# A change to a kernel

A Trainium2 kernel in raw Bass. Each change is traced through the code before it is run; then its result is given, and at the end why.

## The inputs

The reference program's inputs, by name, type and shape:

~~~text
x: float32 [8, 128, 256]
ctx_2048: float32 [8, 128, 256]
mask_Bx1x2048_fk1: float32 [8, 1, 256]
mask_BxS2_bk0: bool [8, 128]
L0_xattn_Wq: float32 [128, 128]
L0_xattn_bq: float32 [128]
L0_xattn_Wk: float32 [128, 128]
L0_xattn_bk: float32 [128]
L0_xattn_Wv: float32 [128, 128]
L0_xattn_bv: float32 [128]
L0_ffn_gate_w: float32 [256, 8]
L0_ffn_gate_b: float32 [8]
L0_ffn_w1: float32 [8, 256, 1024]
L0_ffn_b1: float32 [8, 1024]
L0_ffn_w2: float32 [8, 1024, 256]
L0_ffn_b2: float32 [8, 256]
L1_xattn_context_lens: int32 [1]
L1_xattn_Wq: float32 [256, 256]
L1_xattn_bq: float32 [256]
L1_xattn_gq: float32 [256]
L1_xattn_Wk: float32 [256, 256]
L1_xattn_bk: float32 [256]
L1_xattn_gk: float32 [256]
L1_xattn_Wv: float32 [256, 256]
L1_xattn_bv: float32 [256]
L1_xattn_Wk_img: float32 [256, 256]
L1_xattn_bk_img: float32 [256]
L1_xattn_gk_img: float32 [256]
L1_xattn_Wv_img: float32 [256, 256]
L1_xattn_bv_img: float32 [256]
L1_xattn_Wo: float32 [256, 256]
L1_xattn_bo: float32 [256]
L1_ffn_W1: float32 [1024, 256]
L1_ffn_b1: float32 [1024]
L1_ffn_W2: float32 [256, 1024]
L1_ffn_b2: float32 [256]
L1_ffn_s_act1: float32 [1]
L1_ffn_s_act2: float32 [1]
L2_xattn_Wq: float32 [256, 2048]
L2_xattn_Wk: float32 [256, 2048]
L2_xattn_Wv: float32 [256, 2048]
L2_xattn_Wo: float32 [2048, 256]
L2_ffn_W: float32 [256, 256]
L2_ffn_b: float32 [256]
L2_ffn_lora_A: float32 [8, 16, 256]
L2_ffn_lora_B: float32 [8, 256, 16]
L2_ffn_gate_w: float32 [8, 256]
L2_ffn_gate_b: float32 [8]
L3_ffn_attn_norm_w: float32 [256]
L3_ffn_q_w: float32 [2048, 256]
L3_ffn_k_w: float32 [512, 256]
L3_ffn_v_w: float32 [512, 256]
L3_ffn_o_w: float32 [256, 2048]
L3_ffn_q_norm_w: float32 [128]
L3_ffn_k_norm_w: float32 [128]
L3_ffn_ffn_norm_w: float32 [256]
L3_ffn_gate_w: float32 [8, 256]
L3_ffn_wg: float32 [8, 176, 256]
L3_ffn_wu: float32 [8, 176, 256]
L3_ffn_wd: float32 [8, 256, 176]
~~~

## The kernel

This version passes the check below. Parts that the changes do not touch are left out, as marked.

~~~python
from contextlib import ExitStack
import numpy as np
import concourse.bass as bass
from concourse import mybir
F32 = mybir.dt.float32
BF16 = mybir.dt.bfloat16
U8 = mybir.dt.uint8
U32 = mybir.dt.uint32
I32 = mybir.dt.int32
ALU = mybir.AluOpType
ACT = mybir.ActivationFunctionType
AX = mybir.AxisListType
B, T, D = 8, 128, 256
# ... lines 14 to 44 left out
def build(nc, x, ctx, ctxT, mask, maskT, kvmask, a_wqT, a_wkT, a_wvT, a_bq, a_bk, a_bv, a_sel,
# ... lines 46 to 50 left out
    with ex:
# ... lines 52 to 55 left out
        P = ex.enter_context(nc.psum_tensor("P", [128, 8, 512], F32))
# ... lines 57 to 915 left out
        def before(n, k=1, j=None):
# ... lines 917 to 939 left out
        after = Arena(big3)
        after.at = ar3.at
# ... lines 942 to 1257 left out
        def s23_dve(dve):
# ... lines 1259 to 1294 left out
            def divide(h):
                n, c = divmod(h, 2)
                dve.wait_ge(c_pv, h + 1)
                dve.reciprocal(c_rzt[:, c, :], P[:, 6, c * D + T:c * D + 2 * T]).then_inc(c_rz, 1)
                dve.wait_ge(c_rz, h + 1)
                if n > 0:
                    dve.wait_ge(c_y, n)
                dve.tensor_tensor(c_OT[:, c, :], P[:, 6, c * D:c * D + T], c_rzt[:, c, :], ALU.mult).then_inc(c_o, 1)
# ... lines 1303 to 1336 left out
            for w in WINDOWS:
# ... lines 1338 to 1342 left out
                if odd and 0 <= w - 1 < HALVES:
                    divide(w - 1)
# ... lines 1345 to 1358 left out
                else:
                    if 0 <= k - 2 < B:
                        quantise(k - 2, 0)
                    if 0 <= w < HALVES:
                        divide(w)
# ... lines 1364 to 1485 left out
        NM = 4 * B
        LAST = NM - 1
        h_pq, h_pkv, h_qt, h_kt, h_s, h_t, h_pv, h_y, i_lg, i_lt, i_up, i_dn = pe_again = (
            a_qk, a_p1, a_p2, a_pv, a_v, a_mt, a_ot, c_pj, c_tr, c_s, c_t, c_pv)
        (h_tab, h_h2, h_r1, h_qrd, h_k1, h_k2, h_krd, h_vs, h_max, h_bias, h_rz, h_pn, h_oT, h_hid, h_x,
# ... lines 1491 to 1493 left out
        h_qss, h_kss, h_qT, h_kT, h_exp, h_PT, h_yss, i_lgT, i_sl, h_s0 = act_again = (
# ... lines 1495 to 1553 left out
        def s47_pe(pe, last_rows):
# ... lines 1555 to 1671 left out
            def keys(b):
# ... lines 1673 to 1678 left out
                t.then_inc(h_pkv, 1)
            def values(b):
# ... lines 1681 to 1684 left out
                t.then_inc(h_pkv, 1)
            def queries(m):
                b, g = divmod(m, 4)
                if m > 0:
                    pe.wait_ge(h_qss, m)
                    pe.wait_ge(h_r1, m)
# ... lines 1691 to 1695 left out
                t.then_inc(h_pq, 1)
# ... lines 1697 to 1700 left out
            def turn_keys(b):
                pe.wait_ge(h_krd, b + 1)
                turn(1, h_kr, h_kt)
            def turn_queries(m):
                pe.wait_ge(h_qrd, m + 1)
# ... lines 1706 to 1848 left out
        def turn_normalised(pe, b):
            for k in range(KD):
                t = pe.transpose(P[:, 6, k * 128:k * 128 + 128], XN[:, b, k * 128:k * 128 + 128], idf[:, :])
            t.then_inc(tb_pe, 1)
        def logits_normalised(pe, b):
            for k in range(KD):
                t = pe.matmul(P[:, 6, D + NE * b:D + NE * b + NE], XNT[:, k, b * T:b * T + T], i_gs[:, k, :],
                              start=(k == 0), stop=(k == KD - 1))
            return t
        def copy_normalised(act, b):
            act.wait_ge(tb_pe, 7 * B + b + 1)
            act.activation(XNT[:, :, b * T:b * T + T], P[:, 6, 0:D].rearrange("p (k t) -> p k t", k=KD),
                           ACT.Copy).then_inc(tb_ev, 1)
        def s47_act(act, last_rows):
            copy_rows23, relu = last_rows
            def copy_qk4(m):
                act.wait_ge(e_qk, m + 1)
                if m > 0:
                    act.wait_ge(e_s, m)
                act.activation(e_q.rearrange("p j t -> p (j t)"), P[:, 0, :], ACT.Copy)
                act.activation(e_k.rearrange("p j t -> p (j t)"), P[:, 1, :], ACT.Copy).then_inc(e_qkT, 1)
            def exps4(m):
                act.wait_ge(e_bias, m + 1)
                if m >= 2:
                    act.wait_ge(e_t, m - 1)
                for j in range(4):
                    t = act.activation(e_p[m % 2][:, j, :], P[:, 3 + m % 2, j * T:j * T + T], ACT.Exp,
                                       bias=e_bi[m % 2][:, j:j + 1], scale=SCALE, accum_out=e_z[m % 2][:, j:j + 1])
                t.then_inc(e_exp, 1)
            def copy_probs4(m):
                act.wait_ge(e_t, m + 1)
                if m > 0:
                    act.wait_ge(e_pv, m)
                act.activation(e_pt.rearrange("p j t -> p (j t)"), P[:, 5, :], ACT.Copy).then_inc(e_PT, 1)
            def copy_rows(what, b):
                act.wait_ge(tb_pe, TB_AT[what, b])
                act.activation(XNT[:, :, b * T:b * T + T], P[:, 6, 0:D].rearrange("p (k t) -> p k t", k=KD),
                               ACT.Copy).then_inc(tb_ev, 1)
            def exps_memory(G):
                if row_at(G, 9) is not None:
                    b = row_at(G, 9)
                    act.wait_ge(m_max, b + 1)
                    if b > 0:
                        act.wait_ge(m_tr, b)
                    act.activation(m_t, m_s, ACT.Exp, bias=m_mx, accum_out=m_z).then_inc(m_exp, 1)
            def first(G):
                if row_at(G, 12) is not None:
                    copy_rows("grouped", row_at(G, 12))
                if row_at(G, 6) is not None:
                    b = row_at(G, 6)
                    act.wait_ge(f_g, 9 * b + 2)
                    act.activation(ge[:, b, :], ge[:, b, :], ACT.Exp).then_inc(f_ex, 1)
                if row_at(G, 11) is not None:
                    b = row_at(G, 11)
                    act.wait_ge(xn_ready, XN_AT["memory", b])
                    if b >= 2:
                        act.wait_ge(tb_pe, TB_AT["grouped", b - 2])
                    act.activation(H2[b % 2], XN[:, b, :], ACT.Square, accum_out=h_ss[:, b:b + 1]).then_inc(h_s0, 1)
            def second(G):
                if row_at(G, 5) is not None:
                    copy_rows("lora", row_at(G, 5))
                elif row_at(G, 7) is not None:
                    b = row_at(G, 7)
                    act.wait_ge(f_t, b + 1)
                    if b > 0:
                        act.wait_ge(f_y, b)
                    act.activation(f_xaT, P[:, 6, 0:128], ACT.Copy).then_inc(f_T, 1)
                elif row_at(G, 8) is not None:
                    copy_rows("memory", row_at(G, 8))
                elif row_at(G, 10) is not None:
                    b = row_at(G, 10)
                    act.wait_ge(m_tr, b + 1)
                    if b > 0:
                        act.wait_ge(m_y, b)
                    act.activation(m_pt, P[:, 6, 0:T], ACT.Copy).then_inc(m_T, 1)
            def squares(bank, junk, out, done):
                for j in range(4):
                    t = act.activation(junk[:, j, :], P[:, bank, j * T:j * T + T], ACT.Square, accum_out=out[:, j:j + 1])
                t.then_inc(done, 1)
            def query_squares(m):
                act.wait_ge(h_pq, m + 1)
                if m > 0:
                    act.wait_ge(h_qss, m)
                if m >= 4:
                    act.wait_ge(h_rqs, m - 3)
                squares(0, h_jq, h_qs[:, m % 4, :], h_qss)
            def key_squares(b):
                act.wait_ge(h_pkv, 2 * b + 1)
                if b > 0:
                    act.wait_ge(h_rks, b)
                if b > 1:
                    act.wait_ge(h_yss, b - 1)
                squares(1, h_jk, h_ks, h_kss)
            def copy_keys(b):
                act.wait_ge(h_kt, b + 1)
                act.activation(h_kTs.rearrange("p j t -> p (j t)"), P[:, 1, :], ACT.Copy).then_inc(h_kT, 1)
            def copy_queries(m):
                act.wait_ge(h_qt, m + 1)
                act.activation(h_qTs.rearrange("p j t -> p (j t)"), P[:, 3, :], ACT.Copy).then_inc(h_qT, 1)
            def exps(m):
                act.wait_ge(h_bias, m + 1)
                if m >= 2:
                    act.wait_ge(h_t, m - 1)
                for j in range(4):
                    t = act.activation(h_pr[m % 2][:, j, :], P[:, 4 - 2 * (m % 2), j * T:j * T + T], ACT.Exp,
                                       bias=h_bi[m % 2][:, j:j + 1], scale=h_rq[:, m % 4, j:j + 1],
                                       accum_out=h_z[m % 2][:, j:j + 1])
                t.then_inc(h_exp, 1)
            def copy_probs(m):
                act.wait_ge(h_t, m + 1)
                if m > 0:
                    act.wait_ge(h_pv, m)
                act.activation(h_pts.rearrange("p j t -> p (j t)"), P[:, 5, :], ACT.Copy).then_inc(h_PT, 1)
            def out_squares(b):
                act.wait_ge(h_hid, b + 1)
                act.wait_ge(h_kss, min(b + 2, B))
                act.activation(h_jk[:, 0:2, :].rearrange("p j t -> p (j t)"), h_hh, ACT.Square,
                               accum_out=h_ys).then_inc(h_yss, 1)
            copy_qk4(0)
            relu(B - 2, 0)
            copy_qk4(1)
            exps4(0)
            for m in range(NM):
                if m == CLEAR:
                    again(act, act_again)
                exps_memory(m)
                if m + 1 < NM:
                    exps4(m + 1)
                copy_probs4(m)
                first(m)
                if m + 2 < NM:
                    copy_qk4(m + 2)
                if m == LAST - 1:
                    key_squares(0)
                    query_squares(0)
                if m == LAST:
                    copy_keys(0)
                    copy_queries(0)
                    query_squares(1)
                second(m)
                if m == 0:
                    copy_rows23(B, 7)
                    relu(B - 2, 1)
                if m in (1, 2):
                    relu(B - 1, m - 1)
                if m == 4:
                    act.wait_ge(tb_pe, 4 * B)
                    for i in range(B - FED):
                        act.activation(XNT[:, :, (FED + i) * T:(FED + i) * T + T],
                                       P[:, 6, i * D:i * D + D].rearrange("p (k t) -> p k t", k=KD),
                                       ACT.Copy).then_inc(tb_ev, 1)
            exps(0)
            copy_queries(1)
            query_squares(2)
            for m in range(NM):
                b, g = divmod(m, 4)
                if m - 1 in AHEAD:
                    copy_normalised(act, AHEAD[m - 1])
                exps_memory(NM + m)
                copy_probs(m)
                if m + 1 < NM:
                    exps(m + 1)
                first(NM + m)
                second(NM + m)
                if m + 3 < NM:
                    query_squares(m + 3)
# ... lines 2015 to 2023 left out
        def s47_dve(dve, last_rows):
# ... lines 2025 to 2088 left out
                dve.scalar_tensor_tensor(out=comb[:, b, :], in0=comb[:, b, :], scalar=1.5, in1=ge[:, b, :],
                                         op0=ALU.is_lt, op1=ALU.mult).then_inc(f_g, 1)
                dve.wait_ge(f_g, n + 6)
                dve.tensor_reduce(gm[:, 1, b:b + 1], comb[:, b, :], AX.X, ALU.add).then_inc(f_g, 1)
                dve.wait_ge(f_g, n + 7)
                dve.reciprocal(gm[:, 3, b:b + 1], gm[:, 1, b:b + 1]).then_inc(f_g, 1)
                dve.wait_ge(f_g, n + 8)
                dve.tensor_scalar(comb[:, b, :], comb[:, b, :], gm[:, 3, b:b + 1], None, ALU.mult).then_inc(f_g, 1)
                dve.wait_ge(f_g, n + 9)
                if b > 0:
                    dve.wait_ge(f_t, b)
                dve.tensor_tensor(f_xc.rearrange("p (e r) -> p e r", e=NE), f_XA.rearrange("p (e r) -> p e r", e=NE),
                                  comb[:, b, :].rearrange("p (e a) -> p e a", a=1).broadcast_to([128, NE, 16]),
                                  ALU.mult).then_inc(f_c, 1)
            def early(G):
                for what, at in (("full", 5), ("lora", 8), ("memory", 11)):
                    if row_at(G, at) is not None:
                        b = row_at(G, at)
                        i = LN_AT[what, b]
                        ln_apply(dve, LN_FIRST + 4 * B + i, i % 2, b)
                if row_at(G, 6) is not None:
                    choose(row_at(G, 6))
            def middle(G):
                if row_at(G, 6) is not None:
                    weights(row_at(G, 6))
                elif row_at(G, 9) is not None:
                    b = row_at(G, 9)
                    dve.wait_ge(m_exp, b + 1)
                    dve.reciprocal(m_r, m_z).then_inc(m_rz, 1)
                    dve.wait_ge(m_rz, b + 1)
                    dve.tensor_tensor(m_r, m_r, m_val[:, b:b + 1], ALU.mult).then_inc(m_rv, 1)
                    dve.wait_ge(m_rv, b + 1)
                    dve.tensor_scalar(m_t, m_t, m_r, None, ALU.mult).then_inc(m_pn, 1)
                if row_at(G, 11) is not None:
                    b = row_at(G, 11)
                    dve.wait_ge(h_r0, b + 1)
                    dve.scalar_tensor_tensor(out=H2[b % 2], in0=XN[:, b, :], scalar=h_sr[:, b:b + 1], in1=h_an,
                                             op0=ALU.mult, op1=ALU.mult).then_inc(h_h2, 1)
            def late(G):
                if row_at(G, 4) is not None:
                    b = row_at(G, 4)
                    dve.wait_ge(e_y, b + 1)
                    dve.tensor_tensor(X[:, b, :], X[:, b, :], P[:, 7, 0:D], ALU.add).then_inc(e_x, 1)
                    means("full", b, (e_x, b + 1))
                if row_at(G, 5) is not None:
                    b = row_at(G, 5)
                    dve.wait_ge(f_pj, b + 1)
                    dve.tensor_tensor(f_tmp, P[:, 6, 0:D], f_bs[:, 0:D], ALU.add)
                    dve.tensor_tensor(f_XA, P[:, 6, D:D + 128], f_bs[:, D:D + 128], ALU.add)
                    dve.tensor_tensor(LG[:, b, :], P[:, 6, D + 128:NF], f_bs[:, D + 128:NF], ALU.add).then_inc(f_one, 1)
                    dve.wait_ge(f_one, b + 1)
                    dve.tensor_tensor(X[:, b, :], X[:, b, :], f_tmp, ALU.add).then_inc(f_x1, 1)
                if row_at(G, 7) is not None:
                    b = row_at(G, 7)
                    dve.wait_ge(f_y, b + 1)
                    dve.wait_ge(f_x1, b + 1)
                    dve.tensor_tensor(X[:, b, :], X[:, b, :], P[:, 6, 0:D], ALU.add).then_inc(f_x2, 1)
                    means("lora", b, (f_x2, b + 1))
                if row_at(G, 8) is not None:
                    b = row_at(G, 8)
                    dve.wait_ge(m_sc, b + 1)
                    if b > 0:
                        dve.wait_ge(m_exp, b)
                    dve.scalar_tensor_tensor(out=m_s, in0=P[:, 6, 0:T], scalar=1.0 / 16.0,
                                             in1=m_mul[:, b * T:b * T + T], op0=ALU.mult, op1=ALU.mult).then_inc(m_a, 1)
                    dve.wait_ge(m_a, b + 1)
                    dve.tensor_tensor(m_s, m_s, m_add[:, b * T:b * T + T], ALU.add).then_inc(m_b, 1)
                    dve.wait_ge(m_b, b + 1)
                    dve.tensor_reduce(m_mx, m_s, AX.X, ALU.max, negate=True).then_inc(m_max, 1)
                if row_at(G, 10) is not None:
                    b = row_at(G, 10)
                    dve.wait_ge(m_y, b + 1)
                    dve.tensor_tensor(X[:, b, :], X[:, b, :], P[:, 6, 0:D], ALU.add).then_inc(m_x, 1)
                    means("memory", b, (m_x, b + 1))
            def rotate(bank, C, S, done):
                src = P[:, bank, :].rearrange("p (j d) -> p j d", j=4)
                dve.tensor_tensor(h_t1, src, C.rearrange("p (a d) -> p a d", a=1).broadcast_to([128, 4, 128]), ALU.mult)
                for a in (0, 64):
                    t = dve.tensor_tensor(h_t2[:, :, a:a + 64], src[:, :, 64 - a:128 - a],
                                          S[:, a:a + 64].rearrange("p (a d) -> p a d", a=1).broadcast_to([128, 4, 64]),
# ... lines 2169 to 2175 stand in the diff
                rotate(0, h_Cq, h_Sq, h_r1)
                dve.wait_ge(h_r1, m + 1)
                if m >= 2:
# ... lines 2179 to 2185 stand in the diff
                dve.wait_ge(h_k1, b + 1)
                dve.tensor_tensor(h_t1, h_t1, h_t2, ALU.add).then_inc(h_k2, 1)
                dve.wait_ge(h_k2, b + 1)
                dve.wait_ge(h_rks, b + 1)
                if b > 0:
                    dve.wait_ge(h_kt, b)
                dve.tensor_tensor(h_kr, h_t1, h_rk.rearrange("p (j a) -> p j a", a=1).broadcast_to([128, 4, T]),
                                  ALU.mult).then_inc(h_krd, 1)
            def copy_values(b):
                dve.wait_ge(h_pkv, 2 * b + 2)
                if b >= 2:
                    dve.wait_ge(h_pv, 4 * b - 4)
                dve.tensor_copy(h_V[b % 2], P[:, 1, :]).then_inc(h_vs, 1)
            def maxima(m):
                dve.wait_ge(h_s, m + 1)
                dve.tensor_reduce(h_mx[m % 2], P[:, 4 - 2 * (m % 2), :].rearrange("p (j t) -> p j t", j=4), AX.X,
                                  ALU.max, negate=True).then_inc(h_max, 1)
                dve.wait_ge(h_max, m + 1)
                dve.wait_ge(h_rqs, m + 1)
                dve.tensor_tensor(h_bi[m % 2], h_mx[m % 2], h_rq[:, m % 4, :], ALU.mult).then_inc(h_bias, 1)
            def divide(m):
                dve.wait_ge(h_exp, m + 1)
                dve.reciprocal(h_r[m % 2], h_z[m % 2]).then_inc(h_rz, 1)
                dve.wait_ge(h_rz, m + 1)
                dve.tensor_tensor(h_pr[m % 2], h_pr[m % 2], h_r[m % 2].rearrange("p (j a) -> p j a", a=1)
                                  .broadcast_to([128, 4, T]), ALU.mult).then_inc(h_pn, 1)
            def copy_out(m):
                dve.wait_ge(h_pv, m + 1)
                dve.tensor_copy(h_o.rearrange("p j t -> p (j t)"), P[:, 5, :]).then_inc(h_oT, 1)
            def hidden(b):
                dve.wait_ge(h_y, b + 1)
                if b > 0:
                    dve.wait_ge(h_yss, b)
                dve.tensor_tensor(h_hh, P[:, 7, 0:D], XN[:, b, :], ALU.add).then_inc(h_hid, 1)
                dve.wait_ge(h_hid, b + 1)
                dve.tensor_tensor(X[:, b, :], X[:, b, :], h_hh, ALU.add).then_inc(h_x, 1)
            def normalise(b):
                dve.wait_ge(h_yrs, b + 1)
                dve.scalar_tensor_tensor(out=XN[:, b, :], in0=h_hh, scalar=h_yr, in1=h_fn, op0=ALU.mult,
                                         op1=ALU.mult).then_inc(xn_ready, 1)
            add2(B - 1)
            copy_values4(0)
            feed(B - 3)
            apply("attend", B - 1)
            apply("feed", B - 3)
            maxima4(0)
            divide4(0)
            for m in range(NM):
                if m == CLEAR:
                    again(dve, dve_again)
                if m > 0:
                    copy_out4(m - 1)
                if m + 1 < NM:
                    maxima4(m + 1)
                early(m)
                if m in (2, 4):
                    apply("feed", B - 3 + m // 2)
                if m + 1 < NM:
                    divide4(m + 1)
                if m in (1, 3):
                    feed(B - 2 + m // 2)
                if m + 1 < NM:
                    copy_values4(m + 1)
                if m in (0, 2):
                    for i in range(2):
                        quantise(B - 2 + m // 2, i)
                if m == 5:
                    masks()
                if m == CLEAR + 3:
                    tables()
                middle(m)
                if m == LAST - 1:
                    rotate_keys(0)
                    rotate_queries(0)
                if m == LAST:
                    rotate_queries(1)
                    copy_values(0)
                late(m)
            copy_out4(LAST)
            maxima(0)
            divide(0)
            rotate_queries(2)
            for m in range(NM):
                b, g = divmod(m, 4)
                if m > 0:
                    copy_out(m - 1)
                if b > 0 and g == 0:
                    copy_values(b)
                if m + 1 < NM:
                    maxima(m + 1)
                early(NM + m)
                if b > 0 and g == 1:
                    normalise(b - 1)
                if b + 1 < B and g == 2:
                    rotate_keys(b + 1)
                    divide(m + 1)
                if m + 3 < NM:
                    rotate_queries(m + 3)
                if m + 1 < NM and not (b + 1 < B and g == 2):
                    divide(m + 1)
                middle(NM + m)
                if b > 0 and g == 0:
                    hidden(b - 1)
                late(NM + m)
            copy_out(NM - 1)
            hidden(B - 1)
            normalise(B - 1)
        def s47_pool(pool):
            def row_rms(G):
                b = row_at(G, 11)
                if b is not None:
                    pool.wait_ge(h_s0, b + 1)
                    pool.tensor_scalar(h_sv[:, b:b + 1], h_ss[:, b:b + 1], 1.0 / D, EPS_RMS, ALU.mult, ALU.add).then_inc(
                        h_v0, 1)
                    pool.wait_ge(h_v0, b + 1)
                    pool.tensor_tensor(h_sr[:, b:b + 1], h_sv[:, b:b + 1], mhalf[:, 0:1], ALU.pow).then_inc(h_r0, 1)
            def variance(G):
                for what, at in (("full", 4), ("memory", 10), ("lora", 7)):
                    if row_at(G, at) is not None:
                        i = LN_AT[what, row_at(G, at)]
                        ln_rsqrt(pool, LN_FIRST + 4 * B + i, i % 2)
            def query_rms(m):
                pool.wait_ge(h_qss, m + 1)
                pool.tensor_scalar(h_qv[:, m % 4, :], h_qs[:, m % 4, :], HD * EPS_RMS, None, ALU.add).then_inc(h_qve, 1)
                pool.wait_ge(h_qve, m + 1)
                if m >= 4:
                    pool.wait_ge(h_exp, m - 3)
                pool.tensor_tensor(h_rq[:, m % 4, :], h_qv[:, m % 4, :], mhalf[:, 0:4], ALU.pow).then_inc(h_rqs, 1)
            def key_rms(b):
                pool.wait_ge(h_kss, b + 1)
                pool.tensor_scalar(h_kv, h_ks, 1.0 / HD, EPS_RMS, ALU.mult, ALU.add).then_inc(h_kve, 1)
                pool.wait_ge(h_kve, b + 1)
                if b > 0:
                    pool.wait_ge(h_krd, b)
                pool.tensor_tensor(h_rk, h_kv, mhalf[:, 0:4], ALU.pow).then_inc(h_rks, 1)
            def out_rms(b):
                pool.wait_ge(h_yss, b + 1)
                pool.tensor_scalar(h_yv, h_ys, 1.0 / D, EPS_RMS, ALU.mult, ALU.add).then_inc(h_yve, 1)
                pool.wait_ge(h_yve, b + 1)
                pool.tensor_tensor(h_yr, h_yv, mhalf[:, 0:1], ALU.pow).then_inc(h_yrs, 1)
            for m in range(NM):
                if m == CLEAR:
                    pool.wait_ge(e_pv, m)
                    again(pool, pool_again)
                    pool.wait_ge(e_pv, m + 1)
                row_rms(m)
                if m == LAST - 1:
                    key_rms(0)
                    query_rms(0)
                if m == LAST:
                    query_rms(1)
                variance(m)
            query_rms(2)
            for m in range(NM):
                b, g = divmod(m, 4)
                row_rms(NM + m)
                if m + 3 < NM:
                    query_rms(m + 3)
                if b > 0 and g == 0:
                    out_rms(b - 1)
                if b + 1 < B and g == 0:
                    key_rms(b + 1)
                variance(NM + m)
            out_rms(B - 1)
        NW = 6
        ir1 = Arena(big1)
        ir1.at = 4096
        i_w1 = [ir1.view([128, KD, 2 * I3]) for _ in range(NW)]
        i_w2 = [ir1.view([IC, 2, D]) for _ in range(NW)]
        i_si, i_hs = ([ir1.view([128, I3]) for _ in range(2)] for _ in range(2))
        i_hT = [ir1.view([IC, 2, 128]) for _ in range(2)]
        i_xg = xg + [ir1.view([128, D]) for _ in range(6)]
        i_gs = sm.view([128, KD, NE])
        i_w = [sem("i_w0"), sem("i_w1"), i_z] + b_w
        IW0 = [0] * 3 + [32 * len(range(u, NB, 3)) for u in range(3)]
        i_xs = b_xg + [a_stk[2][0], a_stk[2][1], e_max, e_bias, e_rz, e_pn]
        NG = len(i_xg)
        IXS0 = [16 * len(range(u, NB, 4)) for u in range(4)] + [0] * 6
        i_rank, IRANK0 = b_lg, 0
        i_tr, ITR0 = b_lt, 1
        i_th, ITH0 = b_cT, 1
        i_pos, IPOS0 = d_hs, 2 * B
# ... lines 2368 to 2677 left out
~~~

## The check

Each version is built for the chip and then run in the instruction-level simulator with its race detector on. The run must end, and the outputs must be finite and agree with the reference within bounds. A version can fail by a data race, a semaphore race, a deadlock, NaN or inf, wrong values, a read of memory that it has not written, or a refusal by the build. The simulator fills memory that was never written with NaN and refuses most reads of bytes that still belong to an earlier tile.

## Change 1, to the kernel above

~~~diff
--- before.py
+++ after.py
@@ -2169,7 +2169,7 @@
                                           ALU.mult)
                 t.then_inc(done, 1)
             def rotate_queries(m):
-                dve.wait_ge(h_qss, m + 1)
+                dve.wait_ge(h_pq, m + 1)
                 dve.wait_ge(h_krd, 1 + max(m - 1, 0) // 4)
                 if m > 0:
                     dve.wait_ge(h_qrd, m)
@@ -2179,7 +2179,7 @@
                     dve.wait_ge(h_qt, m - 1)
                 dve.tensor_tensor(h_qr[m % 2], h_t1, h_t2, ALU.add).then_inc(h_qrd, 1)
             def rotate_keys(b):
-                dve.wait_ge(h_kss, b + 1)
+                dve.wait_ge(h_pkv, 2 * b + 1)
                 if b > 0:
                     dve.wait_ge(h_qrd, 4 * b + 1)
                 rotate(1, h_Ck, h_Sk, h_k1)
~~~

### Trace

1. The diff, hunk by hunk.
 - Hunk 1, `rotate_queries(m)`: the DVE wait `h_qss >= m + 1` becomes `h_pq >= m + 1`. It guards the reads of PSUM bank 0 into `h_t1` and `h_t2`.
 - Hunk 2, `rotate_keys(b)`: the DVE wait `h_kss >= b + 1` becomes `h_pkv >= 2 * b + 1`. It guards the reads of PSUM bank 1.
 - No buffer, shape or operand changes.

2. Are the new counts right for the data? PE ends `queries(m)` with `t.then_inc(h_pq, 1)`, so m + 1 means queries 0..m are done. `keys(b)` and `values(b)` each end with `then_inc(h_pkv, 1)`. ACT's `key_squares` uses 2b + 1 for keys and `copy_values` uses 2b + 2. For b = 0 the new wait is 1, for b = 3 it is 7, for b = 7 it is 15. The data is written before DVE reads it.

3. Can a reused semaphore satisfy the new wait early? `h_pq` is `a_qk` and `h_pkv` is `a_p1`, both in `pe_again`. The body of `again` is left out. The first new waits come at m = LAST - 1 = 30. The printed `copy_values` already has DVE wait on `h_pkv`, but one trip later. The order of clear against wait depends on unseen lines, so no finding rests on it. PE supplies the printed increments in program order.

4. Can PE overwrite bank 0 or bank 1 under a reader? `queries(m)` has both `pe.wait_ge(h_qss, m)` and `pe.wait_ge(h_r1, m)`, so the next write to bank 0 follows both readers. For bank 1, `turn_keys` waits `h_krd >= b + 1`. DVE raises `h_krd` after `dve.wait_ge(h_rks, b + 1)`, and Pool raises `h_rks` after `pool.wait_ge(h_kss, b + 1)`. The key transposes therefore still follow the squares. Overwriting is closed.

5. What does the old wait order besides data? ACT's `query_squares(m)` waits `h_pq >= m + 1` and runs four Square activations on `P[:, 0, j * T:j * T + T]`, with `h_qss` on the last. DVE's `rotate(0, ...)` reads `P[:, 0, :]` three times, with `h_r1` on the last. Before the change DVE started after all four squares. Afterwards both engines start from the same PE increment. The Trainium skill's PSUM page says that different engines touching one bank and quadrant at once collide, ScalarE-read with VectorE-read included, with mostly wrong data for the readers. Both reads cover 128 partitions, hence all four quadrants.

6. Does another wait still order the two reads of bank 0? At m = 0, `rotate_queries(0)` waits `h_pq >= 1` and `h_krd >= 1`. The latter leads through `h_rks` to `h_kss >= 1`, which is `key_squares(0)`. ACT issues `key_squares(0)` before `query_squares(0)`, so this gives nothing about the query squares. In the other direction, `query_squares(0)` waits only `h_pq >= 1`. No printed path joins the pair.

7. A middle trip: loop m = 9, query 12. DVE has passed `maxima(10)`, with `h_rqs >= 11`, so queries up to 10 are squared. `rotate_queries(12)` waits `h_pq >= 13`, `h_krd >= 1 + 11 // 4 = 3`, `h_qrd >= 12` and, inside, `h_qt >= 11`. None needs `h_qss >= 13`. ACT's `query_squares(12)` waits `h_pq >= 13`, `h_qss >= 12` and `h_rqs >= 9`, none of which comes from rotation 12. The last query, 31, has the same form at loop m = 28: `h_pq >= 32` on both sides.

8. Bank 1 in `rotate_keys(b)`. At b = 0 ACT's `key_squares(0)` and DVE's `rotate(1, ...)` both start at `h_pkv >= 1`. The wait `h_rks >= b + 1` comes after the rotation's PSUM reads and cannot order them. For b = 1, DVE adds `h_qrd >= 5` and ACT adds `h_rks >= 1`; neither orders the pair. For b = 7, DVE needs `h_qrd >= 29` and ACT `h_rks >= 7` and `h_yss >= 6`, again not each other. This pair comes before the query pair in DVE program order.

9. Could the changed waits close a cycle? PE raises `h_pq` and `h_pkv` before either consumer, and ACT's squares already depended on them. The new waits are implied by the old ones, so they add no dependency that was absent. A deadlock is closed.

10. Other effects: `rotate_keys` still takes `h_rk` only after `h_rks`, and `rotate_queries` uses no squared sum. The printed arithmetic keeps its inputs. Other printed ACT/DVE sharing of a bank is ordered, as with `maxima` and `exps` through `h_bias`.

11. Weighing: the certain fault is the missing order between ACT and DVE reads of PSUM bank 1 at `rotate_keys(0)`, followed by bank 0 at each query. They can be ready together on the same PE increment. Data, overwrite and deadlock checks close; the semaphore clear remains unseen. The remaining doubt is whether two reads are reported; the check counts PSUM bank conflicts among races. The forecast is a bank conflict, met first at bank 1.

Verdict before the run: it fails with a data race (chance of passing: 10 in 100).

### Result

The version failed with a data race.

~~~text
PsumBankConflict: PSUM bank conflict (core 0): DVE READ(P) and the earlier Activation READ(P) both use PSUM bank 1, partitions 0-31, and nothing orders them: the earlier instruction is Activation instruction #929 and engine DVE is only synchronized with Activation instructions through #925.
Prior Instruction I-4148 : ACT Activation out=[dt.float32@big3_set+9344:[[10800, 128], [1, 128]], dt.float32@small_set+4059:[[4400, 128], [1, 1]]] in=[dt.float32@P_set+896:[[4096, 128], [1, 128]], 0, 1, 0] func=ActivationFunctionType.Square  update:S[c_ss]++1
Current Instruction I-7450 : DVE TensorTensor wait:S[a_p1]>=1 out=[dt.float32@big3_set+7424:[[10800, 128], [1, 512]]] in=[dt.float32@P_set+512:[[4096, 128], [1, 512]], dt.float32@big2_set+6168:[[10240, 128], [0, 4], [1, 128]]] op=AluOpType.mult 
~~~

## Trying a fix

Step 8 found it: the message's DVE TensorTensor waiting `a_p1 >= 1` is `rotate(1, ...)` under `h_pkv`, against Activation #929, a Square of `key_squares(0)`. Pool's `key_rms` needs squares early, so keys regain `h_kss`. Steps 5 to 7's query pair needs `h_r1` before squares.

~~~diff
--- before.py
+++ after.py
@@ -1928,4 +1928,5 @@
             def query_squares(m):
                 act.wait_ge(h_pq, m + 1)
+                act.wait_ge(h_r1, m + 1)
                 if m > 0:
                     act.wait_ge(h_qss, m)
@@ -2180,5 +2181,5 @@
                 dve.tensor_tensor(h_qr[m % 2], h_t1, h_t2, ALU.add).then_inc(h_qrd, 1)
             def rotate_keys(b):
-                dve.wait_ge(h_pkv, 2 * b + 1)
+                dve.wait_ge(h_kss, b + 1)
                 if b > 0:
                     dve.wait_ge(h_qrd, 4 * b + 1)
~~~

Bank 1 is again squared before it is rotated. Bank 0 keeps the early `h_pq` start, and ACT squares only after the last rotation read raises `h_r1`. PE still waits for both. The new risk is a deadlock: ACT's left-out lines likely place `out_squares` and `key_squares` early enough for `normalise` and `rotate_keys`, as Pool's order suggests. At the first trip `h_bias`-like ordering through `e_bias` puts the DVE clear before ACT's new wait. Chance of passing: 77 in 100.

The patched version passed the check.

The run confirms that ordering both ACT/DVE read pairs clears every report; it was not run on a chip. The patch cures the fault. Hunk 2 of the change is given back, so `rotate_keys` starts after the key squares again, and the query squares now wait for the rotation. Neither hunk was tested alone. The places of `out_squares` and `key_squares`, and of the clear at the unprinted `CLEAR`, were guesses at left-out lines.

## Why change 1 failed

The deciding rule, on the Trainium skill's PSUM page, is that two engines may not use one bank and quadrant at once, reads included. Before the change `h_kss >= b + 1` kept the readers of bank 1 apart and `h_qss >= m + 1` those of bank 0.

A chip is at risk as well: the page reports `PSUM_COLLISION` and wrong read data when ScalarE and VectorE reads overlap. Not run on a chip.

The trace in hindsight. The forecast was right, by the right cause. Step 8 decided it, with the rule from step 5, and both hold.

Some closings claim more than the printed lines give. Step 4's "Overwriting is closed" omits `values(b)`, whose waits are left out. Step 8's remarks on b = 1 and b = 7 rest on the named waits alone, since ACT's later `key_squares` calls are not printed. Step 10 names one pair for all other sharing. Step 3 left the semaphore clear open.

The result settles that read against read is reported. The bank 0 pair of steps 6 and 7 is not named by the message; the patched version orders it too, so no run shows it being reported.

To carry over. When a wait on one reader's completion is replaced by a wait on the producer, check whether the old wait also kept two different engines apart in the same PSUM bank and quadrant; two reads need an order too.
